# A change to a kernel

A Trainium2 kernel in raw Bass. Each change is traced through the code before it is run; then its result is given, and at the end why.

## The inputs

From the reference program:

~~~python
kernel_name = 'mk_gnn_resnorm_d4_gnn_r16_31a1ea'
~~~

The reference program's inputs, by name, type and shape:

~~~text
x: float32 [3125, 64]
src: int32 [103125]
dst: int32 [103125]
edge_attr_16: float32 [103125, 16]
edge_type_16: int32 [103125]
edge_type_4: int32 [103125]
edge_weight1: float32 [103125, 1]
L0_gnn_We: float32 [16, 64]
L0_gnn_be: float32 [64]
L0_gnn_W1: float32 [64, 64]
L0_gnn_b1: float32 [64]
L0_gnn_W2: float32 [64, 64]
L0_gnn_b2: float32 [64]
L1_gnn_We1: float32 [64, 128]
L1_gnn_as_e1: float32 [8, 16]
L1_gnn_ad_e1: float32 [8, 16]
L1_gnn_b_e1: float32 [128]
L1_gnn_bn1_g: float32 [128]
L1_gnn_bn1_b: float32 [128]
L1_gnn_We2: float32 [128, 256]
L1_gnn_as_e2: float32 [8, 32]
L1_gnn_ad_e2: float32 [8, 32]
L1_gnn_b_e2: float32 [32]
L1_gnn_Wd1: float32 [32, 128]
L1_gnn_as_d1: float32 [8, 16]
L1_gnn_ad_d1: float32 [8, 16]
L1_gnn_b_d1: float32 [128]
L1_gnn_bn2_g: float32 [128]
L1_gnn_bn2_b: float32 [128]
L1_gnn_Wd2: float32 [128, 512]
L1_gnn_as_d2: float32 [8, 64]
L1_gnn_ad_d2: float32 [8, 64]
L1_gnn_b_d2: float32 [64]
L2_gnn_W: float32 [4, 64, 64]
L2_gnn_b: float32 [4, 64]
L2_gnn_w_ih: float32 [192, 64]
L2_gnn_w_hh: float32 [192, 64]
L2_gnn_b_ih: float32 [192]
L2_gnn_b_hh: float32 [192]
L3_gnn_weight: float32 [16, 64, 64]
~~~

## The kernel

This version passes the check below. Parts that the changes do not touch are left out, as marked.

~~~python
from contextlib import ExitStack
import concourse.bass as bass
from concourse import mybir
ALU = mybir.AluOpType
ACT = mybir.ActivationFunctionType
AX = mybir.AxisListType.X
F32 = mybir.dt.float32
I32 = mybir.dt.int32
BF16 = mybir.dt.bfloat16
N, E, D = 3125, 103125, 64
NB = 25
NP = NB * 128
ACW = NP + 128
NS = 31
HALF = 50
NT = 806
NTP = 812
SP, SL = 116, 896
K = 13
# ... lines 20 to 24 left out
SW = 128 * NS
KG = 16
GR = [(c, min(KG, NT - c)) for c in range(0, NT, KG)]
NGR = len(GR)
SPL = 4064
class Sig:
    def __init__(self, sem, step=1):
        self.sem, self.step, self.sent, self.taken = sem, step, 0, 0
    def one(self):
        self.sent += self.step
        return self.sem, self.step
    def now(self):
        return self.sem, self.sent
    def next(self):
        self.taken += self.step
        return self.sem, self.taken
def build(nc, I, out):
    with ExitStack() as ctx:
        ctx.enter_context(nc.allow_non_contiguous_dma(reason="bias columns"))
        v, a, t, g, s = nc.vector, nc.scalar, nc.tensor, nc.gpsimd, nc.sync
        def sb(name, shape, dt=F32):
            return ctx.enter_context(nc.sbuf_tensor(name, shape, dt))
        def sig(name):
            return Sig(ctx.enter_context(nc.semaphore(name)))
        def dsig(name):
            return Sig(ctx.enter_context(nc.semaphore(name)), 16)
        def dram(name, shape, dt=F32):
            return nc.dram_tensor(name, shape, dt).ap()
        ps = [ctx.enter_context(nc.psum_tensor(f"ps{i}", [128, 512], F32)) for i in range(8)]
        V, A, T = sig("dve_done"), sig("act_done"), sig("pe_done")
        t2v, t2a, a2v = sig("pe_for_dve"), sig("pe_for_act"), sig("act_for_dve")
        const = sig("pool_consts")
        ident = sb("ident", [128, 128])
# ... lines 58 to 63 left out
        dst0 = sb("dst0", [128, 7], I32)
# ... lines 65 to 67 left out
        xT = pool[:, 0:NP]
        wl = pool[:, NP:NP + 1600]
        arena = pool[:, NP + 1600:NP + 1600 + 18716]
        ACC = sb("ACC", [128, 5 * SPL])
        acc4 = ACC[:, 0:4 * ACW].rearrange("p (i n) -> p i n", i=4)
# ... lines 73 to 96 stand in the diff
        brow = arena[0:1, 2000:2000 + NT]
        cb = arena[0:SP, 3000:3016]
        ws = arena[0:SP, 8000:8000 + SL]
# ... lines 100 to 124 left out
        mark = {}
# ... lines 126 to 136 left out
        def vector_scan(dst, src, back, init):
# ... lines 138 to 141 left out
            else:
                v.tensor_tensor_scan(out=dst, data0=ns[:, :], data1=src, initial=init,
# ... lines 144 to 150 stand in the diff
            v.wait_ge(*t2v.next())
            v.tensor_copy(er, ps[5][0:1, 0:SP]).then_inc(*V.one())
            v.memset(cr[:, SP - 1:SP] if back else cr[:, 0:1], 0.0).then_inc(*V.one())
# ... lines 154 to 293 left out
        def sync_multiplicity(gi):
# ... lines 295 to 302 left out
            if gi % 2 == 0:
                s.dma_start(cnt4[gi // 2][:, 0:2 * HALF * 128].rearrange("p (r c) -> p r c", r=8),
                            zero.unsqueeze(1).to_broadcast([128, 8, 1600])).then_inc(*filled.one())
        def tensor_prep():
            t.wait_ge(*const.now())
            t.wait_ge(*mark["brow"])
            for i, (lo, hi) in enumerate(HALVES):
                mm = t.matmul(ps[i][:, 0:hi - lo], ones[0:1, 0:128], brow[:, lo:hi], start=True, stop=True)
            mm.then_inc(*t2v.one())
            t.wait_ge(*mark["cb"])
# ... lines 313 to 319 stand in the diff
                t.wait_ge(*mark["carried", back])
                t.transpose(ps[6][0:SP, 0:1], cr, ident[0:1, 0:1]).then_inc(*t2v.one())
            t.wait_ge(*mark["ws"])
            for c0, m in ((0, 4), (4, 3)):
                for c in range(c0, c0 + m):
                    mm = t.transpose(ps[c0 // 4][:, SP * (c - c0):SP * (c - c0) + SP],
# ... lines 326 to 362 left out
        def vector_add_windows(gi, FA, o, added):
            regs = vector_windows(gi)
            for c, (k0, m) in enumerate(CHUNKS):
                bk = (NC_ * gi + c) % 6
                v.wait_ge(o["mm"].sem, NC_ * gi + c + 1)
                for i in range(m):
# ... lines 369 to 372 left out
                    add = v.tensor_tensor(out=win, in0=win, in1=ps[bk][0:FA, 128 * i:128 * i + 128], op=ALU.add)
# ... lines 374 to 378 left out
                    g.wait_ge(o["mm"].sem, NC_ * (gi - 1))
# ... lines 380 to 387 left out
                v.wait_ge(o["mm"].sem, NC_ * (gi - 1))
# ... lines 389 to 514 left out
                    a.wait_ge(o_l0["mm"].sem, NC_ * (gi - 1))
                a.wait_ge(*mark["l0_pre", gi])
                a.activation(mb[b][:, :, 0:64], gb0[b], ACT.Relu).then_inc(*o_l0["msg"].one())
        def tensor_l0():
            t.wait_ge(*w0.now())
            for gi in range(NG):
# ... lines 521 to 524 left out
                for k in range(K):
                    mm = t.matmul(ps[6 + k // 8][:, 64 * (k % 8):64 * (k % 8) + 64], ea[b][:, 128 * k:128 * k + 128],
                                  We, start=True, stop=True)
                mm.then_inc(*eam.one())
                t.wait_ge(o_l0["oh"].sem, gi + 1)
# ... lines 530 to 547 left out
        def gpsimd_l0():
            g.wait_ge(*lists.now())
            g.wait_ge(*mark["l0_ready"])
            gpsimd_gather(I["x"], srcT, gb0, arrived_l0, o_l0)
        vector_l0()
        scalar_l0()
# ... lines 554 to 559 stand in the diff
            v.wait_ge(*V.now())
# ... lines 561 to 565 left out
            v.wait_ge(*t2v.next())
# ... lines 567 to 593 left out
        def tensor_l0_end():
            t.wait_ge(*mark["cum"])
            for b in range(NB):
                mm = t.matmul(ps[7][:, b:b + 1], cum[:, 128 * b:128 * b + 128], onz[:, 0:1], start=True, stop=True)
# ... lines 598 to 604 left out
            for j, b0 in enumerate(range(0, NB, 8)):
                nb = min(8, NB - b0)
                if j >= 2:
                    t.wait_ge(*mark["mlp", j - 2])
                for b in range(b0, b0 + nb):
                    o = ps[2 + j % 2][:, D * (b - b0):D * (b - b0) + D]
                    t.matmul(o, xT[0:D, 128 * b:128 * b + 128], W2, start=True, stop=False)
                    mm = t.matmul(o, ones[0:1, 0:128], b2, start=False, stop=True)
                mm.then_inc(*t2v.one())
        vector_l0_end()
# ... lines 615 to 630 stand in the diff
        A5 = ACC[:, :].rearrange("p (i n) -> p i n", i=5)
        CHS = [(c, min(512, SW - c)) for c in range(0, SW, 512)]
        nsum = pool[:, 16300:16300 + ACW]
        def scatter_counts(c0, c1):
            for c in range(c0, c1):
                g.indirect_dma_start(
                    out=cnt_d, out_offset=bass.IndirectOffsetOnAxis(ap=cidx[:, c:c + 1], axis=0),
                    in_=cval[:, c:c + 1], in_offset=None).then_inc(*counted.one())
# ... lines 639 to 678 left out
        def vector_slot_nodes():
# ... lines 680 to 682 left out
            v.tensor_tensor(out=relS[:, 0:NS], in0=relS[:, 0:NS], in1=ps[6][:, 0:NS], op=ALU.subtract).then_inc(*V.one())
            v.wait_ge(*V.now())
        def tensor_slot_nodes():
            t.wait_ge(*tile_out.now())
            for b in range(NS):
                t.matmul(ps[7][:, b:b + 1], nrow[:, 128 * b:128 * b + 128], onec[0:1, 0:1], start=True, stop=True)
# ... lines 689 to 706 stand in the diff
            ini_d = dram(name + "_ini", (896, 8))
            sdt_d = edge_d.rearrange("(e q) h -> e (q h)", e=128)
            layer = "abcd".index(name)
            tm0, to0, tq0 = tile_mm.sent, tile_oh.sent, tile_out.sent
# ... lines 711 to 739 stand in the diff
                    v.tensor_tensor(out=pr, in0=w, in1=vec[0:kin, :], op=ALU.mult).then_inc(*V.one())
                    v.wait_ge(*V.now())
                    v.tensor_reduce(out=wa[:, 8 * k:8 * k + 8], in_=pr.rearrange("p (h c) -> p h c", h=8),
# ... lines 743 to 794 stand in the diff
                g.wait_ge(*mark["scores"])
# ... lines 796 to 822 stand in the diff
            half_no, before = {}, 0
            for gi in range(NGR):
                for c, n in halves(gi):
                    half_no[c] = before
                    before += 1
# ... lines 828 to 834 stand in the diff
            def vector_edge_scores(gi):
                b, (c, n) = gi % 2, GR[gi]
                k = c % RT
                v.wait_ge(gat_g[gi % 3].sem, g0[gi % 3] + 16 * sum(GR[x][1] for x in range(gi % 3, gi + 1, 3)))
                v.tensor_copy(sc[:, b, 0:8 * n].rearrange("p (k h) -> p k h", h=8),
                              gbr[:, k:k + n, 0:8]).then_inc(*packed.one())
            def vector_edge_logits(gi):
                b, (c, n) = gi % 2, GR[gi]
                r = 8 * n
                e, sg = et[0:r, b, :], seg[0:r, b, :]
                v.wait_ge(lists_g[b].sem, l0[b] + 32 * (gi // 2 + 1))
                v.wait_ge(eT.sem, et0 + gi + 1)
                v.tensor_tensor_scan(out=e, data0=sg[:, 0:128], data1=ps[7][0:r, 128:256], initial=iniT[0:r, gi:gi + 1],
                                     op0=ALU.add, op1=ALU.max).then_inc(*V.one())
                v.wait_ge(*V.now())
                v.tensor_tensor(out=e, in0=e, in1=ps[7][0:r, 0:128], op=ALU.add).then_inc(*V.one())
                v.wait_ge(*V.now())
                v.scalar_tensor_tensor(out=e, in0=e, scalar=0.2, in1=e, op0=ALU.mult, op1=ALU.max).then_inc(*V.one())
                v.wait_ge(*V.now())
                v.tensor_tensor_scan(out=fw[0:r, :], data0=sg[:, 0:128], data1=e, initial=-BIG, op0=ALU.add,
                                     op1=ALU.max).then_inc(*V.one())
                v.wait_ge(*V.now())
                v.tensor_tensor_scan(out=rv(ml[0:r, :]), data0=rv(sg[:, 1:129]), data1=rv(fw[0:r, :]), initial=-BIG,
                                     op0=ALU.add, op1=ALU.max).then_inc(*V.one())
                v.wait_ge(*V.now())
# ... lines 860 to 888 stand in the diff
                b, (c, n) = gi % 2, GR[gi]
# ... lines 890 to 910 stand in the diff
                for gi in range(NGR):
                    c, n = GR[gi]
                    _, regs = nc.values_load_multi_w_load_instructions(
                        dstT[0:1, c:c + n], engines=[mybir.EngineType.Activation], min_val=0, max_val=N,
# ... lines 915 to 926 stand in the diff
                t.transpose(ps[7][0:8 * n, 0:128], sc[:, b, 0:8 * n], ident[:, :]).then_inc(*eT.one())
            def tensor_turn_back(gi):
# ... lines 929 to 983 stand in the diff
                for gi in range(NGR):
                    b, (c, n) = gi % 2, GR[gi]
                    if gi >= 2:
                        s.wait_ge(logit.sem, lg0 + gi - 1)
                    s.dma_start(seg[:, b, :], seg_d[gi, :, :]).then_inc(*lists_g[b].one())
                    s.dma_start(sdl[:, b, 0:8 * n], sdt_d[:, 8 * c:8 * (c + n)]).then_inc(*lists_g[b].one())
# ... lines 990 to 1000 left out
            gpsimd_pass()
# ... lines 1002 to 1009 stand in the diff
                s.wait_ge(*wready.now())
                s.wait_ge(*slot_out.now())
                for j, o in ((1, negS), (0, conS), (2, lastS)):
# ... lines 1013 to 1020 stand in the diff
                v.tensor_tensor_scan(out=top, data0=negS[:, 0:SW], data1=m_, initial=-BIG, op0=ALU.add,
# ... lines 1022 to 1026 left out
                v.tensor_tensor(out=m_, in0=m_, in1=tops, op=ALU.subtract).then_inc(*V.one())
# ... lines 1028 to 1045 left out
            def scalar_shares():
                a.wait_ge(*mark["slot_x"])
                a.activation(Z[1][0:8, 0:SW], m_, ACT.Exp).then_inc(*a2v.one())
            def blocks(j):
                return range(4 * j, min(4 * j + 4, NS)) if 0 <= j < len(CHS) else ()
            def vector_merge():
                if layer == 0:
                    vector_slot_nodes()
                v.wait_ge(*V.now())
# ... lines 1055 to 1064 stand in the diff
                            v.wait_ge(slot_mm.sem, smm0 + b - 1)
                        v.tensor_tensor(out=shot[b % 2], in0=iota[:, :], in1=relS[:, b:b + 1].to_broadcast([128, 128]),
# ... lines 1067 to 1071 left out
            def vector_slot_add(b):
# ... lines 1073 to 1080 left out
                win = nsum[0:nout, bass.ds(held["regs"][b % 16], 128)]
# ... lines 1082 to 1095 left out
            def tensor_merge_slots():
                if layer == 0:
                    tensor_slot_nodes()
                t.wait_ge(*mark["shares"])
# ... lines 1100 to 1118 stand in the diff
                tensor_node(NS - 1)
            def vector_mean():
                if dst is not None:
                    v.wait_ge(gat_b.sem, b0_ + 16)
                    v.wait_ge(*slot_add.now())
# ... lines 1124 to 1146 stand in the diff
                v.wait_ge(*V.now())
                v.tensor_reduce(out=part, in_=x.rearrange("p (b n) -> p b n", b=25), axis=AX,
                                op=ALU.add).then_inc(*V.one())
                v.wait_ge(*V.now())
                v.tensor_reduce(out=p[:, 3:4], in_=part, axis=AX, op=ALU.add).then_inc(*V.one())
                v.wait_ge(*V.now())
                v.tensor_scalar(p[:, 3:4], p[:, 3:4], 1.0 / N, None, ALU.mult).then_inc(*V.one())
                v.wait_ge(*V.now())
                v.tensor_scalar(x, x, p[:, 3:4], None, ALU.subtract).then_inc(*V.one())
                v.wait_ge(*V.now())
                v.tensor_tensor(out=o, in0=x, in1=x, op=ALU.mult).then_inc(*V.one())
                v.wait_ge(*V.now())
                v.tensor_reduce(out=part, in_=o.rearrange("p (b n) -> p b n", b=25), axis=AX,
                                op=ALU.add).then_inc(*V.one())
                v.wait_ge(*V.now())
                v.tensor_reduce(out=p[:, 4:5], in_=part, axis=AX, op=ALU.add).then_inc(*V.one())
                v.wait_ge(*V.now())
                v.tensor_scalar(p[:, 4:5], p[:, 4:5], 1.0 / N, 1e-5, ALU.mult, ALU.add).then_inc(*V.one())
                mark["bn_var"] = V.now()
                v.wait_ge(*a2v.next())
                v.reciprocal(p[:, 5:6], p[:, 5:6]).then_inc(*V.one())
                v.wait_ge(*V.now())
                v.tensor_tensor(out=p[:, 5:6], in0=p[:, 5:6], in1=p[:, 1:2], op=ALU.mult).then_inc(*V.one())
                v.memset(xT[:, N:NP], 0.0).then_inc(*V.one())
                mark["bn_scale"] = V.now()
            def scalar_bn():
                a.wait_ge(*mark["bn_var"])
                a.activation(p[:, 5:6], p[:, 4:5], ACT.Sqrt).then_inc(*a2v.one())
                a.wait_ge(*mark["bn_scale"])
                a.activation(o, x, ACT.Relu, bias=p[:, 2:3], scale=p[:, 5:6]).then_inc(*A.one())
# ... lines 1177 to 1189 stand in the diff
        barrier()
        idx_in, w2 = dsig("idx_in"), dsig("w2_in")
        for dst_, src_ in ((ew, "ewT"), (idx16, "et16T")):
            s.dma_start(dst_, I[src_][:, :]).then_inc(*idx_in.one())
# ... lines 1194 to 1205 left out
        NR = len(ring)
# ... lines 1207 to 1340 left out
                t.wait_ge(o["oh"].sem, gi + 1)
# ... lines 1342 to 1519 left out
def kernel(**inputs):
# ... lines 1521 to 1532 left out
    rows = np.stack([dpad[t * 128:t * 128 + 130] for t in range(NGR * KG)])
    arr["dstR"] = np.repeat(rows.reshape(NGR, KG, 1, 130), 8, axis=2).reshape(NGR, 8 * KG, 130)
    nxt = rows[:NT, 2:].copy()
# ... lines 1536 to 1548 stand in the diff
    arr["et4T"] = lay_t(a["edge_type_4"])
# ... lines 1550 to 1574 left out
~~~

## The check

Each version is built for the chip and then run in the instruction-level simulator with its race detector on. The run must end, and the outputs must be finite and agree with the reference within bounds. A version can fail by a data race, a semaphore race, a deadlock, NaN or inf, wrong values, a read of memory that it has not written, or a refusal by the build. The simulator fills memory that was never written with NaN and refuses most reads of bytes that still belong to an earlier tile. The race detector takes semaphore waits and drains, with what follows from them, as order. Queue order serves between TensorE's matmuls and transposes, except in the row-tile case below; on another engine it does not order a compute instruction's write after an earlier compute instruction's read, whatever the distance. It also counts as data races, when nothing orders them, two engines on one PSUM bank and 32-partition quadrant, reads included; two matmuls from different row tiles of one tiling mode into one bank and quadrant; and two Pool instructions in which different Q7 cores both read or both write the same 16 partitions, the cores being counted from each operand's start partition. A wait on an engine's compute instruction covers its earlier compute instructions. Most reads of SBUF or PSUM bytes last written under another tensor's name are refused, padding included.

## Change 1, to the kernel above

~~~diff
--- before.py
+++ after.py
@@ -73,24 +73,23 @@
         acc = acc4[:, 0, :]
         wsT = sb("wsT", [128, NTP])
         sdn = sb("sdn", [128, NB, 8])
-        ssn = sb("ssn", [128, NB, 8])
         gates = acc4[0:D, 1, 0:1536]
         idx16 = acc4[:, 1, 1536:1536 + NT].bitcast(I32)
         ew = acc4[:, 1, 1536 + NT:1536 + 2 * NT]
-        cst = sb("cst_s", [128, 992])
-        hx = {16: cst[0:8, 0:128], 32: cst[0:8, 128:384], 64: cst[0:8, 384:896]}
-        sel = {32: cst[:, 896:928], 64: cst[:, 928:992]}
+        cst = sb("cst_s", [128, 1676])
+        hx = {16: cst[0:8, 0:144], 32: cst[0:8, 144:444], 64: cst[0:8, 444:1004]}
+        sel = {16: cst[:, 1004:1260], 32: cst[:, 1260:1356], 64: cst[:, 1356:1676]}
         endT = sb("endT", [128, NT])
-        small = sb("small", [128, 256])
+        small = sb("small", [128, 240])
         onec = sb("onec", [128, 1])
         cfl = sb("cfl", [SP, 2])
-        frow = sb("frow", [8, 2, SP])
+        aux = sb("aux", [128, 2 * SP])
+        frow = aux[0:8, :].rearrange("p (a q) -> p a q", a=2)
         node = sb("node", [128, NB], I32)
-        relS = sb("relS", [128, NS + 1])
-        winS = sb("winS", [1, NS + 1], I32)
-        first2 = sb("first2", [128, NB], I32)
-        fpair = sb("fpair", [128, NB, 2])
-        low = sb("low", [128, NB], I32)
+        relS = small[:, 208:240]
+        winS = aux[0:1, 100:132].bitcast(I32)
+        first2, low = aux[:, 0:NB].bitcast(I32), aux[:, NB:2 * NB].bitcast(I32)
+        fpair = aux[:, 50:100].rearrange("p (b k) -> p b k", k=2)
         ne = arena[0:SP, 9000:9000 + SL]
         dstS = arena[0:SP, 0:SL + 2].bitcast(I32)
         srcS = arena[0:SP, 4000:4000 + SL].bitcast(I32)
@@ -144,7 +143,7 @@
                                      op0=ALU.mult, op1=ALU.add).then_inc(*V.one())
         def vector_carry(ends, back):
             er, cr = small[0:1, 0:SP], small[0:1, SP:2 * SP]
-            res, cmp_ = small[0:SP, 240:241], small[0:SP, 248:249]
+            res, cmp_ = small[0:SP, 232:233], small[0:SP, 236:237]
             v.wait_ge(*V.now())
             v.tensor_copy(cmp_, ends).then_inc(*V.one())
             mark["ends", back] = V.now()
@@ -313,7 +312,7 @@
             for k in range(2):
                 mm = t.transpose(ps[2][0:8, SP * k:SP * (k + 1)], cb[:, 8 * k:8 * k + 8], ident[0:SP, 0:SP])
             mm.then_inc(*t2v.one())
-            cmp_, cr = small[0:SP, 248:249], small[0:1, SP:2 * SP]
+            cmp_, cr = small[0:SP, 236:237], small[0:1, SP:2 * SP]
             for back in (False, True):
                 t.wait_ge(*mark["ends", back])
                 t.transpose(ps[5][0:1, 0:SP], cmp_, ident[0:SP, 0:SP]).then_inc(*t2v.one())
@@ -554,6 +553,13 @@
         sync_l0()
         tensor_l0()
         gpsimd_l0()
+        L = "L1_gnn_"
+        gat_w = dsig("gat_w")
+        def sync_weights(kin, C, W_in, as_in, ad_in):
+            HC = 8 * C
+            s.dma_start(wl[0:kin, 0:HC], W_in[:, :]).then_inc(*gat_w.one())
+            for o, x in ((512, as_in), (1024, ad_in)):
+                s.dma_start(wl[:, o:o + HC], x.rearrange("h c -> (h c)").partition_broadcast(128)).then_inc(*gat_w.one())
         def vector_l0_end():
             v.wait_ge(*added_l0.now())
             v.memset(onz, 1.0).then_inc(*V.one())
@@ -615,16 +621,18 @@
         scalar_l0_end()
         tensor_l0_end()
         norm_and_transpose()
+        s.wait_ge(*mark["mlp", 3])
+        sync_weights(64, 16, I[L + "We1"], I[L + "as_e1"], I[L + "ad_e1"])
         barrier()
         packed, eT, mxT = sig("gat_packed"), sig("gat_eT"), sig("gat_maxT")
         logit, prob, wready = sig("gat_logit"), sig("gat_prob"), sig("gat_weighted")
         tile_mm, tile_oh, tile_out = sig("gat_tile_mm"), sig("gat_tile_oh"), sig("gat_tile_out")
         lists_g = [dsig("gat_lists0"), dsig("gat_lists1")]
-        gat_w, gat_d, gat_sc, gat_b = (dsig(f"gat_{x}") for x in ("w", "dd", "sc", "bias"))
+        gat_d, gat_sc, gat_b = (dsig(f"gat_{x}") for x in ("dd", "sc", "bias"))
         ini_in, ini_out, ini_back = dsig("gat_ini_in"), dsig("gat_ini_out"), dsig("gat_ini_back")
-        tab = [dsig(f"gat_table{j}") for j in range(4)]
+        tab = dsig("gat_table")
         gat_g = [dsig(f"gat_rows{j}") for j in range(3)]
-        slots_in = dsig("gat_slots_in")
+        slots_in, bn_in = dsig("gat_slots_in"), dsig("bn_in")
         flag_in, slot_out = dsig("flag_in"), dsig("slot_out")
         scale_mm, scaled, turned, turn_out = sig("gat_scale_mm"), sig("gat_scaled"), sig("gat_turned"), sig("gat_turn_out")
         slot_hot, slot_mm, slot_add = sig("gat_slot_hot"), sig("gat_slot_mm"), sig("gat_slot_add")
@@ -689,18 +697,26 @@
             mm = t.matmul(ps[6][:, 0:NS], ones[0:1, 0:128], nrow[:, 0:SW].rearrange("o (b c) -> o b c", c=128)[:, :, 0],
                           start=True, stop=True)
             mm.then_inc(*t2v.one())
-        def gat(name, kin, C, W_in, as_in, ad_in, dst):
+        PLANES = {16: (72, 2, 64), 32: (100, 3, 64), 64: (112, 5, 96)}
+        BK = (0, 1, 2, 3, 5, 6, 7)
+        STORES = ((0, 8), (8, 8), (16, 8), (24, 1))
+        def gat(name, kin, C, dst, following, bn):
             HC = 8 * C
             RW = HC + 8
-            na = HC // 128
+            M, NPL, MX = PLANES[C]
+            RS = M * NPL
+            mxc = M * (NPL - 1) + MX
             nout = 128 if dst is None else C
+            S, R = {16: (4, 3), 32: (2, 3), 64: (2, 2)}[C]
             w = wl[0:kin, 0:HC]
             av, dv = wl[:, 512:512 + HC], wl[:, 1024:1024 + HC]
             ht = dram(name + "_h", (NP, RW))
             dtb = dram(name + "_d", (NP, 8))
-            hb = [arena[:, j * RW:(j + 1) * RW] for j in range(4)]
-            pr = arena[0:kin, 4 * RW:4 * RW + HC]
-            wa = arena[0:kin, 4 * RW + HC:4 * RW + HC + 16]
+            hb = arena[:, 0:NB * RW].rearrange("p (b f) -> p b f", f=RW)
+            pr = arena[0:kin, NB * RW:NB * RW + HC]
+            wa = arena[0:kin, NB * RW + HC:NB * RW + HC + 16]
+            CB = 512 // HC
+            chunks = [(b0, min(CB, NB - b0)) for b0 in range(0, NB, CB)]
             sco = ps[4][:, 0:16 * NB].rearrange("p (b k) -> p b k", k=16)
             ini = small[:, 96:152].rearrange("p (j h) -> p j h", h=8)
             iniT = small[:, 152:208]
@@ -711,29 +727,29 @@
             pk0, et0, mx0, lg0, pb0, wr0 = (x.sent for x in (packed, eT, mxT, logit, prob, wready))
             sc_0, sd_0, tn0, to_0, hot0, smm0, sad0 = (
                 x.sent for x in (scale_mm, scaled, turned, turn_out, slot_hot, slot_mm, slot_add))
-            tab0 = [x.sent for x in tab]
             g0 = [x.sent for x in gat_g]
             l0 = [x.sent for x in lists_g]
-            w0_, d0_, sc0, b0_ = (x.sent for x in (gat_w, gat_d, gat_sc, gat_b))
-            ii0, io0, ib0 = ini_in.sent, ini_out.sent, ini_back.sent
+            d0_, sc0, b0_ = (x.sent for x in (gat_d, gat_sc, gat_b))
+            weights = gat_w.now()
+            ii0, io0, ib0, tab0 = ini_in.sent, ini_out.sent, ini_back.sent, tab.sent
             def sync_table():
-                s.dma_start(w, W_in[:, :]).then_inc(*gat_w.one())
-                s.dma_start(av, as_in.rearrange("h c -> (h c)").partition_broadcast(128)).then_inc(*gat_w.one())
-                s.dma_start(dv, ad_in.rearrange("h c -> (h c)").partition_broadcast(128)).then_inc(*gat_w.one())
                 if layer == 0:
                     sync_slot_map()
                 s.wait_ge(*mark["scores"])
                 s.dma_start(dtb.rearrange("(b p) h -> p b h", p=128), sdn[:, :, :]).then_inc(*gat_d.one())
-                for b in range(NB):
-                    s.wait_ge(*mark["row_s", b])
-                    s.wait_ge(*mark["row_h", b])
-                    s.dma_start(ht[128 * b:128 * b + 128, :], hb[b % 4]).then_inc(*tab[b % 4].one())
+                s.wait_ge(*mark["row_s"])
+                for b0, n in STORES:
+                    for i, (c0, m) in enumerate(chunks):
+                        if c0 < b0 + n and c0 + m > b0:
+                            s.wait_ge(*mark["row_h", i])
+                    s.dma_start(ht[128 * b0:128 * (b0 + n), :].rearrange("(b p) f -> p b f", p=128),
+                                hb[:, b0:b0 + n, :]).then_inc(*tab.one())
                 s.wait_ge(ini_in.sem, ii0 + 16 * 7)
                 s.dma_start(ini_d.rearrange("(j p) h -> p j h", p=128), ini).then_inc(*ini_out.one())
                 s.wait_ge(*ini_out.now())
                 s.dma_start(fw[0:56, :], ini_d.rearrange("(g k) h -> g (k h)", k=KG)).then_inc(*ini_back.one())
             def vector_table():
-                v.wait_ge(gat_w.sem, w0_ + 48)
+                v.wait_ge(*weights)
                 v.wait_ge(*V.now())
                 for k, vec in ((0, av), (1, dv)):
                     v.wait_ge(*V.now())
@@ -743,52 +759,51 @@
                                     axis=AX, op=ALU.add).then_inc(*V.one())
                 mark["wa"] = V.now()
                 v.wait_ge(*t2v.next())
-                v.tensor_copy(ssn[:, :, :], sco[:, :, 0:8]).then_inc(*V.one())
                 v.tensor_copy(sdn[:, :, :], sco[:, :, 8:16]).then_inc(*V.one())
                 mark["scores"] = V.now()
-                v.wait_ge(*V.now())
-                for b in range(NB):
-                    j = b % 4
-                    if b >= 4:
-                        v.wait_ge(tab[j].sem, tab0[j] + 16 * (b // 4))
-                    v.tensor_copy(hb[j][:, 0:8], ssn[:, b, :]).then_inc(*V.one())
-                    mark["row_s", b] = V.now()
-                    if b % 2:
+                v.tensor_copy(hb[:, :, 0:8], sco[:, :, 0:8]).then_inc(*V.one())
+                mark["row_s"] = V.now()
+                for i, (b0, n) in enumerate(chunks):
+                    if i % 2:
                         v.wait_ge(*t2v.next())
-                        v.tensor_copy(hb[j][:, 8:RW], ps[j][:, 0:HC]).then_inc(*V.one())
-                        mark["row_h", b] = V.now()
-                v.memset(ACC[:, 0:(na + 1) * SPL], 0.0).then_inc(*V.one())
+                        v.tensor_copy(hb[:, b0:b0 + n, 8:RW],
+                                      ps[BK[i % 7]][:, 0:n * HC].rearrange("p (b f) -> p b f", f=HC)).then_inc(*V.one())
+                        mark["row_h", i] = V.now()
+                v.memset(ACC[:, 0:NPL * SPL], 0.0).then_inc(*V.one())
                 mark["sums_zero"] = V.now()
-                for j in range(4):
-                    v.wait_ge(tab[j].sem, tab0[j] + 16 * len(range(j, NB, 4)))
-                v.memset(pm[:, :, :, :], 0.0).then_inc(*V.one())
+                v.wait_ge(tab.sem, tab0 + 16 * len(STORES))
+                if RS > RW + 8:
+                    v.memset(gbr[:, :, RW:RS], 0.0).then_inc(*V.one())
                 v.wait_ge(*t2v.next())
-                v.tensor_copy(iniT, ps[6][:, 0:56]).then_inc(*V.one())
+                v.tensor_copy(iniT, ps[4][:, 448:504]).then_inc(*V.one())
                 v.wait_ge(*V.now())
             def scalar_table():
-                for b in range(0, NB, 2):
-                    j = b % 4
-                    if b >= 4:
-                        a.wait_ge(tab[j].sem, tab0[j] + 16 * (b // 4))
-                    a.wait_ge(*t2a.next())
-                    a.activation(hb[j][:, 8:RW], ps[j][:, 0:HC], ACT.Copy).then_inc(*A.one())
-                    mark["row_h", b] = A.now()
+                for i, (b0, n) in enumerate(chunks):
+                    if i % 2 == 0:
+                        a.wait_ge(*t2a.next())
+                        a.activation(hb[:, b0:b0 + n, 8:RW],
+                                     ps[BK[i % 7]][:, 0:n * HC].rearrange("p (b f) -> p b f", f=HC),
+                                     ACT.Copy).then_inc(*A.one())
+                        mark["row_h", i] = A.now()
             def tensor_table():
-                t.wait_ge(gat_w.sem, w0_ + 48)
+                t.wait_ge(*weights)
                 t.wait_ge(*mark["wa"])
                 for b in range(NB):
                     mm = t.matmul(ps[4][:, 16 * b:16 * b + 16], xT[0:kin, 128 * b:128 * b + 128], wa,
                                   start=True, stop=True)
                 mm.then_inc(*t2v.one())
-                for b in range(NB):
-                    if b >= 4:
-                        t.wait_ge(*mark["row_h", b - 4])
-                    t.matmul(ps[b % 4][:, 0:HC], xT[0:kin, 128 * b:128 * b + 128], w, start=True,
-                             stop=True).then_inc(*(t2v if b % 2 else t2a).one())
-                for b in range(NB - 4, NB):
-                    t.wait_ge(*mark["row_h", b])
+                for i, (b0, n) in enumerate(chunks):
+                    if i >= 7:
+                        t.wait_ge(*mark["row_h", i - 7])
+                    for b in range(b0, b0 + n):
+                        mm = t.matmul(ps[BK[i % 7]][:, HC * (b - b0):HC * (b - b0 + 1)], xT[0:kin, 128 * b:128 * b + 128],
+                                      w, start=True, stop=True)
+                    mm.then_inc(*(t2v if i % 2 else t2a).one())
+                for i in range(max(len(chunks) - 7, 0), len(chunks)):
+                    t.wait_ge(*mark["row_h", i])
+                t.wait_ge(*mark["row_s"])
                 t.wait_ge(ini_back.sem, ib0 + 16)
-                t.transpose(ps[6][:, 0:56], fw[0:56, :], ident[0:56, 0:56]).then_inc(*t2v.one())
+                t.transpose(ps[4][:, 448:504], fw[0:56, :], ident[0:56, 0:56]).then_inc(*t2v.one())
             def gpsimd_table():
                 if layer == 0:
                     gpsimd_flags()
@@ -796,27 +811,29 @@
                 g.wait_ge(*mark["start"])
                 g.wait_ge(*zeroed.now())
                 for b in range(NB):
+                    if b == 8:
+                        g.wait_ge(gat_d.sem, d0_ + 16)
+                        for j in range(7):
+                            g.indirect_dma_start(out=ini[:, j, :], out_offset=None, in_=dtb,
+                                                 in_offset=bass.IndirectOffsetOnAxis(ap=dst0[:, j:j + 1], axis=0)
+                                                 ).then_inc(*ini_in.one())
                     rows = min(128, N + 1 - 128 * b)
                     g.indirect_dma_start(
                         out=edge_d, out_offset=bass.IndirectOffsetOnAxis(ap=start[0:rows, b:b + 1], axis=0),
                         in_=sdn[0:rows, b, :], in_offset=None).then_inc(*gat_sc.one())
-                g.wait_ge(gat_d.sem, d0_ + 16)
-                for j in range(7):
-                    g.indirect_dma_start(out=ini[:, j, :], out_offset=None, in_=dtb,
-                                         in_offset=bass.IndirectOffsetOnAxis(ap=dst0[:, j:j + 1], axis=0)
-                                         ).then_inc(*ini_in.one())
-            RT = 32 if na == 4 else 48
-            OHT = 24 if na == 4 else 32
-            o0 = RT * RW
+            RT = 32 if C == 64 else 48
+            OHT = 24 if C == 64 else 32
+            o0 = RT * RS
             o1 = o0 + OHT * 128
-            gbr = pool[:, 0:o0].rearrange("p (k f) -> p k f", f=RW)
+            gbr = pool[:, 0:o0].rearrange("p (k f) -> p k f", f=RS)
             ohr = pool[:, o0:o1].rearrange("p (k f) -> p k f", f=128)
-            pm = pool[:, o1:o1 + 1280].rearrange("p (b k f) -> p b k f", b=2, f=40)
-            et = pool[:, o1 + 1280:o1 + 1536].rearrange("p (b f) -> p b f", b=2)
-            sdl = pool[:, o1 + 1536:o1 + 1792].rearrange("p (b f) -> p b f", b=2)
-            seg = pool[:, o1 + 1792:o1 + 2050].rearrange("p (b f) -> p b f", b=2)
-            fw, ml = pool[:, o1 + 2050:o1 + 2178], pool[:, o1 + 2178:o1 + 2306]
-            sc = pool[:, o1 + 2306:o1 + 2562].rearrange("p (b f) -> p b f", b=2)
+            et = pool[:, o1:o1 + 256].rearrange("p (b f) -> p b f", b=2)
+            sdl = pool[:, o1 + 256:o1 + 512].rearrange("p (b f) -> p b f", b=2)
+            seg = pool[:, o1 + 512:o1 + 770].rearrange("p (b f) -> p b f", b=2)
+            fw, ml = pool[:, o1 + 770:o1 + 898], pool[:, o1 + 898:o1 + 1026]
+            sc = pool[:, o1 + 1026:o1 + 1282].rearrange("p (b f) -> p b f", b=2)
+            def set_of(tile):
+                return tile // S + 1
             def halves(gi):
                 c, n = GR[gi]
                 return [(c + k, min(8, n - k)) for k in range(0, n, 8)]
@@ -828,7 +845,7 @@
             def vector_edge_onehot(c, n):
                 h, k = half_no[c], c % OHT
                 if h >= OHT // 8:
-                    v.wait_ge(tile_mm.sem, tm0 + c - OHT + 8)
+                    v.wait_ge(tile_mm.sem, tm0 + set_of(c - OHT + 7))
                 v.tensor_tensor(out=ohr[:, k:k + n, :], in0=iota[:, :].unsqueeze(1).to_broadcast([128, n, 128]),
                                 in1=rel[:, c:c + n].unsqueeze(2).to_broadcast([128, n, 128]),
                                 op=ALU.is_equal).then_inc(*tile_oh.one())
@@ -860,29 +877,32 @@
                 v.tensor_tensor(out=e, in0=e, in1=ml[0:r, :], op=ALU.subtract).then_inc(*logit.one())
             def vector_edge_weights(gi):
                 b, (c, n) = gi % 2, GR[gi]
-                if gi >= 2:
-                    v.wait_ge(tile_mm.sem, tm0 + GR[gi - 1][0])
+                rows = gbr[:, c % RT:c % RT + n, :]
                 v.wait_ge(mxT.sem, mx0 + gi + 1)
-                v.tensor_tensor(out=pm[:, b, 0:n, 0:8], in0=ps[7][:, 256:256 + 8 * n].rearrange("p (k h) -> p k h", h=8),
+                v.tensor_tensor(out=rows[:, :, 0:8], in0=ps[6][:, 0:8 * n].rearrange("p (k h) -> p k h", h=8),
                                 in1=wsT[:, c:c + n].unsqueeze(2).to_broadcast([128, n, 8]), op=ALU.mult).then_inc(*V.one())
-                v.tensor_tensor(out=pm[:, b, 0:n, 32:40],
-                                in0=ps[7][:, 384:384 + 8 * n].rearrange("p (k h) -> p k h", h=8),
+                v.tensor_tensor(out=rows[:, :, mxc:mxc + 8],
+                                in0=ps[6][:, 128:128 + 8 * n].rearrange("p (k h) -> p k h", h=8),
                                 in1=endT[:, c:c + n].unsqueeze(2).to_broadcast([128, n, 8]), op=ALU.mult).then_inc(*V.one())
                 v.wait_ge(*V.now())
                 for c1, m in halves(gi):
-                    k, j = c1 % RT, c1 - c
-                    gv = gbr[:, k:k + m, 8:RW].rearrange("p k (h c) -> p k h c", h=8)
-                    v.tensor_tensor(out=gv, in0=gv, in1=pm[:, b, j:j + m, 0:8].unsqueeze(3).to_broadcast([128, m, 8, C]),
+                    j = c1 - c
+                    gv = rows[:, j:j + m, 8:RW].rearrange("p k (h c) -> p k h c", h=8)
+                    v.tensor_tensor(out=gv, in0=gv, in1=rows[:, j:j + m, 0:8].unsqueeze(3).to_broadcast([128, m, 8, C]),
                                     op=ALU.mult).then_inc(*wready.one())
+            def vector_edge_prepare(gi):
+                hs = halves(gi)
+                vector_edge_scores(gi)
+                vector_edge_onehot(*hs[0])
+                vector_edge_logits(gi)
+                if len(hs) > 1:
+                    vector_edge_onehot(*hs[1])
             def vector_pass():
+                vector_edge_prepare(0)
                 for gi in range(NGR):
-                    hs = halves(gi)
-                    vector_edge_scores(gi)
-                    vector_edge_onehot(*hs[0])
-                    vector_edge_logits(gi)
-                    if len(hs) > 1:
-                        vector_edge_onehot(*hs[1])
                     vector_edge_weights(gi)
+                    if gi + 1 < NGR:
+                        vector_edge_prepare(gi + 1)
                     if layer == 0:
                         vector_slot_map(gi)
             def scalar_exp(gi):
@@ -890,21 +910,30 @@
                 e = et[0:8 * n, b, :]
                 a.wait_ge(logit.sem, lg0 + gi + 1)
                 a.activation(e, e, ACT.Exp).then_inc(*prob.one())
+            def planes(tile):
+                st, k = tile // S, tile % S
+                if C == 16:
+                    return [ps[2 * (st % R) + k // 2][0:M, 256 * (k % 2):256 * (k % 2) + 256]]
+                if C == 32:
+                    return [ps[2 * (st % R) + k][0:M, 0:384]]
+                return [ps[2 * (st % R) + k][0:M, 0:512], ps[4 + st % R][0:M, 128 * k:128 * k + 128]]
             def scalar_slots(tile, reg):
-                a.wait_ge(tile_mm.sem, tm0 + tile + 1)
-                if tile:
-                    a.wait_ge(tile_out.sem, tq0 + tile)
-                win = A5[:, :, tile:SPL]
-                if na < 4:
-                    a.activation(win[:, 0:na + 1, bass.ds(reg, 128)],
-                                 ps[tile % 7][:, 0:128 * (na + 1)].rearrange("p (i c) -> p i c", c=128),
-                                 ACT.Copy).then_inc(*tile_out.one())
+                last = tile % S == S - 1 or tile == NT - 1
+                if tile % S == 0:
+                    a.wait_ge(tile_mm.sem, tm0 + set_of(tile))
+                    if tile:
+                        a.wait_ge(tile_out.sem, tq0 + set_of(tile) - 1)
                 else:
-                    a.activation(win[:, 0:4, bass.ds(reg, 128)],
-                                 ps[tile % 4][:, 0:512].rearrange("p (i c) -> p i c", c=128), ACT.Copy).then_inc(*A.one())
-                    a.activation(win[0:40, 4, bass.ds(reg, 128)], ps[4 + tile % 3][0:40, 0:128],
-                                 ACT.Copy).then_inc(*tile_out.one())
                     a.wait_ge(*A.now())
+                win = A5[0:M, :, tile:SPL]
+                pl = planes(tile)
+                if C == 64:
+                    a.activation(win[:, 0:4, bass.ds(reg, 128)], pl[0].rearrange("p (i c) -> p i c", c=128),
+                                 ACT.Copy).then_inc(*A.one())
+                    a.activation(win[:, 4, bass.ds(reg, 128)], pl[1], ACT.Copy).then_inc(*(tile_out if last else A).one())
+                else:
+                    a.activation(win[:, 0:NPL, bass.ds(reg, 128)], pl[0].rearrange("p (i c) -> p i c", c=128),
+                                 ACT.Copy).then_inc(*(tile_out if last else A).one())
             def scalar_pass():
                 a.wait_ge(*mark["sums_zero"])
                 scalar_exp(0)
@@ -915,12 +944,10 @@
                         skip_runtime_bounds_check_because="dstT is clamped to 0..N when it is loaded")
                     for k in range(n):
                         scalar_slots(c + k, regs[k])
-                        if k == 10:
+                        if k == 7 and gi + 1 < NGR:
                             scalar_exp(gi + 1)
             def tensor_turn_scores(gi):
                 b, (c, n) = gi % 2, GR[gi]
-                if gi:
-                    t.wait_ge(wready.sem, wr0 + half_no[GR[gi - 1][0]] + 1)
                 t.wait_ge(lists_g[b].sem, l0[b] + 32 * (gi // 2 + 1))
                 t.transpose(ps[7][0:8 * n, 128:256], sdl[:, b, 0:8 * n], ident[:, :])
                 t.wait_ge(packed.sem, pk0 + gi + 1)
@@ -929,55 +956,52 @@
                 b, (c, n) = gi % 2, GR[gi]
                 r = 8 * n
                 t.wait_ge(logit.sem, lg0 + gi + 1)
-                t.transpose(ps[7][:, 384:384 + r], ml[0:r, :], ident[0:r, 0:r])
+                t.transpose(ps[6][:, 128:128 + r], ml[0:r, :], ident[0:r, 0:r])
                 t.wait_ge(prob.sem, pb0 + gi + 1)
-                t.transpose(ps[7][:, 256:256 + r], et[0:r, b, :], ident[0:r, 0:r]).then_inc(*mxT.one())
-            def tensor_tile(gi, k):
-                b, tile = gi % 2, GR[gi][0] + k
-                if k % 8 == 0:
+                t.transpose(ps[6][:, 0:r], et[0:r, b, :], ident[0:r, 0:r]).then_inc(*mxT.one())
+            def tensor_tile(tile):
+                if tile % 8 == 0:
                     t.wait_ge(wready.sem, wr0 + half_no[tile] + 1)
                     t.wait_ge(tile_oh.sem, to0 + half_no[tile] + 1)
-                ring_ = 7 if na < 4 else 3
-                if tile >= ring_:
-                    t.wait_ge(tile_out.sem, tq0 + tile - ring_ + 1)
-                fb = ps[tile % 7] if na < 4 else ps[tile % 4]
-                db = ps[tile % 7][0:40, 128 * na:128 * na + 128] if na < 4 else ps[4 + tile % 3][0:40, 0:128]
-                oh = ohr[:, tile % OHT, :]
-                for i in range(na):
-                    t.matmul(fb[:, 128 * i:128 * i + 128], gbr[:, tile % RT, 8 + 128 * i:136 + 128 * i], oh,
-                             start=True, stop=True)
-                t.matmul(db, pm[:, b, k, :], oh, start=True, stop=True).then_inc(*tile_mm.one())
+                if tile % S == 0 and tile >= R * S:
+                    t.wait_ge(tile_out.sem, tq0 + set_of(tile) - R)
+                pl, oh = planes(tile), ohr[:, tile % OHT, :]
+                for i in range(NPL):
+                    o = pl[i // 4][:, 128 * (i % 4):128 * (i % 4) + 128]
+                    mm = t.matmul(o, gbr[:, tile % RT, M * i:M * i + M], oh, start=True, stop=True)
+                if tile % S == S - 1 or tile == NT - 1:
+                    mm.then_inc(*tile_mm.one())
             def tensor_pass():
                 tensor_turn_scores(0)
                 tensor_turn_back(0)
                 for gi in range(NGR):
-                    for k in range(GR[gi][1]):
-                        tensor_tile(gi, k)
-                        if k == 7:
-                            tensor_turn_scores(gi + 1)
-                        if k == 12:
+                    c, n = GR[gi]
+                    if gi + 1 < NGR:
+                        tensor_turn_scores(gi + 1)
+                    for k in range(n):
+                        tensor_tile(c + k)
+                        if k == 11 and gi + 1 < NGR:
                             tensor_turn_back(gi + 1)
             def gpsimd_pass():
-                for j in range(4):
-                    g.wait_ge(*tab[j].now())
+                g.wait_ge(*tab.now())
                 for gi in range(NGR):
                     c0, n = GR[gi]
                     for c in range(c0, c0 + n):
-                        if c >= RT:
-                            g.wait_ge(tile_mm.sem, tm0 + c - RT + 1)
+                        if c >= RT and c % S == 0:
+                            g.wait_ge(tile_mm.sem, tm0 + set_of(c - RT))
                         g.indirect_dma_start(
-                            out=gbr[:, c % RT, :], out_offset=None, in_=ht,
+                            out=gbr[:, c % RT, 0:RW], out_offset=None, in_=ht,
                             in_offset=bass.IndirectOffsetOnAxis(ap=srcT[:, c:c + 1], axis=0)).then_inc(*gat_g[gi % 3].one())
-                    if layer == 3:
-                        scatter_counts(390 + 6 * gi, 396 + 6 * gi)
+                        if layer == 3:
+                            scatter_counts(180 + 566 * c // NT, 180 + 566 * (c + 1) // NT)
+                g.wait_ge(*tile_out.now())
                 if layer < 3:
-                    scatter_counts(130 * layer, 130 * layer + 130)
+                    scatter_counts(60 * layer, 60 * layer + 60)
                 else:
-                    scatter_counts(390 + 6 * NGR, NT)
+                    scatter_counts(746, NT)
             def sync_pass():
                 s.wait_ge(gat_sc.sem, sc0 + 16 * NB)
-                for x in tab:
-                    s.wait_ge(*x.now())
+                s.wait_ge(*tab.now())
                 if layer == 0:
                     for x in fseg_out:
                         s.wait_ge(*x.now())
@@ -1002,8 +1026,8 @@
             Z = [pool[:, 4064 * j:4064 * (j + 1)] for j in range(4)]
             ybuf = [pool[:, 19700 + 128 * j:19828 + 128 * j] for j in range(2)]
             shot = [pool[:, 19956 + 128 * j:20084 + 128 * j] for j in range(2)]
-            negS, conS, lastS = Z[0][32:40, 0:SW + 1], Z[0][0:8, 0:SW + 1], Z[3][0:8, 0:SW]
-            m_, den = A5[32:40, na, 0:SW], A5[0:8, na, 0:SW]
+            negS, conS, lastS = Z[0][MX:MX + 8, 0:SW + 1], Z[0][0:8, 0:SW + 1], Z[3][0:8, 0:SW]
+            m_, den = A5[MX:MX + 8, NPL - 1, 0:SW], A5[0:8, 0, 0:SW]
             si0 = slots_in.sent
             def sync_slots():
                 s.wait_ge(*tile_mm.now())
@@ -1013,8 +1037,14 @@
                     s.dma_start(o, slot_d[j, 0:o.shape[1]].partition_broadcast(8)).then_inc(*slots_in.one())
                 if dst is not None:
                     s.dma_start(small[0:C, 0:1], dst[1].unsqueeze(1)).then_inc(*gat_b.one())
+                else:
+                    for j, x in enumerate(bn):
+                        s.dma_start(small[:, j:j + 1], x.unsqueeze(1)).then_inc(*bn_in.one())
+                s.wait_ge(*mark["shares"])
+                if following is not None:
+                    sync_weights(*following)
             def vector_slots():
-                top, tops, wgt, tot = Z[1][32:40, 0:SW], Z[2][32:40, 0:SW], Z[1][0:8, 0:SW], Z[2][0:8, 0:SW]
+                top, tops, wgt, tot = Z[1][MX:MX + 8, 0:SW], Z[2][MX:MX + 8, 0:SW], Z[1][0:8, 0:SW], Z[2][0:8, 0:SW]
                 v.wait_ge(*tile_out.now())
                 v.wait_ge(slots_in.sem, si0 + 48)
                 v.memset(nsum[:, :], 0.0).then_inc(*V.one())
@@ -1055,10 +1085,10 @@
                 for j in range(len(CHS) + 1):
                     if j < len(CHS):
                         c, w_ = CHS[j]
-                        for i in range(na):
-                            v.wait_ge(scale_mm.sem, sc_0 + j * na + i + 1)
-                            x = A5[:, i, c:c + w_]
-                            v.tensor_tensor(out=x, in0=x, in1=ps[(j * na + i) % 3][:, 0:w_],
+                        for i in range(NPL):
+                            v.wait_ge(scale_mm.sem, sc_0 + j * NPL + i + 1)
+                            x = A5[0:M, NPL - 1 - i, c:c + w_]
+                            v.tensor_tensor(out=x, in0=x, in1=ps[(j * NPL + i) % 3][0:M, 0:w_],
                                             op=ALU.mult).then_inc(*scaled.one())
                     for b in blocks(j - 1):
                         if b >= 2:
@@ -1100,19 +1130,19 @@
                 for j in range(len(CHS) + 1):
                     if j < len(CHS):
                         c, w_ = CHS[j]
-                        for i in range(na):
-                            n = j * na + i
+                        for i in range(NPL):
+                            n, p = j * NPL + i, NPL - 1 - i
                             if n >= 3:
                                 t.wait_ge(scaled.sem, sd_0 + n - 2)
-                            t.matmul(ps[n % 3][:, 0:w_], hx[C][:, 128 * i:128 * i + 128], den[:, c:c + w_], start=True,
+                            t.matmul(ps[n % 3][0:M, 0:w_], hx[C][:, M * p:M * p + M], den[:, c:c + w_], start=True,
                                      stop=True).then_inc(*scale_mm.one())
                     for b in blocks(j - 1):
-                        t.wait_ge(scaled.sem, sd_0 + na * j)
+                        t.wait_ge(scaled.sem, sd_0 + NPL * j)
                         if b >= 2:
                             t.wait_ge(turn_out.sem, to_0 + b - 1)
-                        for i in range(na):
-                            mm = t.matmul(ps[3 + b % 2][:, 0:nout], A5[:, i, 128 * b:128 * b + 128],
-                                          ident[:, :] if dst is None else sel[C], start=(i == 0), stop=(i == na - 1))
+                        for i in range(NPL):
+                            mm = t.matmul(ps[3 + b % 2][:, 0:nout], A5[0:M, i, 128 * b:128 * b + 128],
+                                          sel[C][0:M, nout * i:nout * i + nout], start=(i == 0), stop=(i == NPL - 1))
                         mm.then_inc(*turned.one())
                         if b:
                             tensor_node(b - 1)
@@ -1124,23 +1154,20 @@
                     v.tensor_scalar(dst[0][0:C, 0:NP], nsum[0:C, 0:NP], 0.125, small[0:C, 0:1], ALU.mult,
                                     ALU.add).then_inc(*V.one())
             vector_slots()
+            sync_slots()
             scalar_shares()
             vector_merge()
             scalar_merge()
             tensor_merge_slots()
-            sync_slots()
             vector_mean()
             for e in (v, a, t, g, s):
                 e.wait_ge(*slot_add.now())
             barrier()
-        bn_in = dsig("bn_in")
-        def batchnorm(b_in, g_in, bb_in):
+        def batchnorm():
             p = small[:, 0:8]
             part = small[:, 16:41]
             x = nsum[:, 0:N]
             o = xT[:, 0:N]
-            for j, src in enumerate((b_in, g_in, bb_in)):
-                s.dma_start(p[:, j:j + 1], src.unsqueeze(1)).then_inc(*bn_in.one())
             def vector_bn():
                 v.wait_ge(*bn_in.now())
                 v.tensor_scalar(x, x, p[:, 0:1], None, ALU.add).then_inc(*V.one())
@@ -1177,13 +1204,14 @@
             vector_bn()
             scalar_bn()
             barrier()
-        L = "L1_gnn_"
-        gat("a", 64, 16, I[L + "We1"], I[L + "as_e1"], I[L + "ad_e1"], None)
-        batchnorm(I[L + "b_e1"], I[L + "bn1_g"], I[L + "bn1_b"])
-        gat("b", 128, 32, I[L + "We2"], I[L + "as_e2"], I[L + "ad_e2"], (xT, I[L + "b_e2"]))
-        gat("c", 32, 16, I[L + "Wd1"], I[L + "as_d1"], I[L + "ad_d1"], None)
-        batchnorm(I[L + "b_d1"], I[L + "bn2_g"], I[L + "bn2_b"])
-        gat("d", 128, 64, I[L + "Wd2"], I[L + "as_d2"], I[L + "ad_d2"], (xT, I[L + "b_d2"]))
+        gat("a", 64, 16, None, (128, 32, I[L + "We2"], I[L + "as_e2"], I[L + "ad_e2"]),
+            (I[L + "b_e1"], I[L + "bn1_g"], I[L + "bn1_b"]))
+        batchnorm()
+        gat("b", 128, 32, (xT, I[L + "b_e2"]), (32, 16, I[L + "Wd1"], I[L + "as_d1"], I[L + "ad_d1"]), None)
+        gat("c", 32, 16, None, (128, 64, I[L + "Wd2"], I[L + "as_d2"], I[L + "ad_d2"]),
+            (I[L + "b_d1"], I[L + "bn2_g"], I[L + "bn2_b"]))
+        batchnorm()
+        gat("d", 128, 64, (xT, I[L + "b_d2"]), None, None)
         vector_add_transposed()
         tensor_add_transposed(xT)
         norm_and_transpose()
@@ -1536,13 +1564,11 @@
     nxt[:, 127] = -1
     arr["dstN"] = nxt.T
     arr["dst0"] = pad(dpad[1::128], 896, N)[:896].reshape(7, 128).T
-    cst = np.zeros((128, 992), np.float32)
-    for o, c in ((0, 16), (128, 32), (384, 64)):
+    cst = np.zeros((128, 1676), np.float32)
+    for o, q, c, m, n in ((0, 1004, 16, 72, 128), (144, 1260, 32, 100, 32), (444, 1356, 64, 112, 64)):
         f = np.arange(8 * c)
-        cst[f // c, o + f] = 1
-    f = np.arange(128)
-    cst[f, 896 + f % 32] = 1
-    cst[f, 928 + f % 64] = 1
+        cst[f // c, o + 8 + f] = 1
+        cst[(8 + f) % m, q + n * ((8 + f) // m) + f % n] = 1
     arr["cst"] = cst
     arr["dstT"] = lay_t(a["dst"], N)
     arr["et4S"] = pad(a["edge_type_4"], SP * SL).reshape(SP, SL)
~~~

### Trace

1. The diff, in order.
- Buffers: `ssn` is dropped and `cst` grows from 992 to 1676 columns. `small` shrinks to 240, with `relS` at 208:240. `aux` (232 columns) carries `frow`, `winS`, `first2`, `low` and `fpair`.
- Carry: scratch moves to columns 232 and 236.
- Weights: `sync_weights` is loaded before the L0 barrier and later during the merges of layers a, b and c.
- Semaphores: one `tab` replaces four, and `bn_in` is created earlier.
- Table: `hb` holds all 25 blocks, seven banks `BK` take chunks, and four stores write `ht`.
- Pass: rows become planes of M columns inside `gbr`, `pm` goes, and `tile_mm`/`tile_out` count sets. Turn-back uses `ps[6]`.
- Merge: NPL planes of M rows with `sel` for every C.
- Host: `cst` is rebuilt.

2. Do columns collide in `small`? `cr` is 116:232, `res` 232, `cmp_` 236, `ini` 96:152, `iniT` 152:208 and `relS` 208:240. Batchnorm uses 0:8 and 16:41. `relS` must live at least from layer 0 to layer 3, and no printed line after its writer overwrites 208:240. In `aux`, `low` ends at 50, `fpair` at 100 and `winS` at 132. All overlap `frow`, whose uses are left out.

3. Does the host layout match? `hx`: 144, 300 and 560 columns, starting at 0, 144 and 444. `sel`: 2*128, 3*32 and 5*64 columns from 1004, 1260 and 1356, ending at 1676. Feature f sits at row column 8+f, so plane (8+f)//M and row (8+f)%M, which is what the host writes. The layouts agree.

4. Row planes. C=16: RS=144, RW=136, mxc=72+64=136, so no pad. C=32: RS=300, RW=264, mxc=264, and the pad 272:300 lies in the memset of 264:300. C=64: RS=560, RW=520, mxc=448+96=544, and the memset covers 520:560. No stationary column is unwritten. `m_` starts at partition 64 or 96, and `Z[1]`, `Z[2]` and `negS` start there too, so the two-input vector operations stay in one quadrant.

5. Pool extents. C=64: o0=17920, o1=20992, end 22274, below 23516. `hb` with `pr` and `wa` ends at 4800+13528=18328, while `fw` starts at 21762. C=16: `fw` starts at 11778 and `hb` with `pr` and `wa` ends at 8344. C=32: 19266 against 11400 plus 272. The DMA into `fw` meets no live `hb`. The pad memset lands on `xT`, `wl` and `hb`; `v.wait_ge(tab.sem, tab0 + 16 * len(STORES))` follows all stores, which follow every `row_h` and so every matmul. Closed.

6. Table banks. C=16 gives 7 chunks, C=32 gives 13 and C=64 gives 25. Chunk i waits for `row_h` i-7, and the tail waits for the last seven, so `ps[6]` and `ps[7]` are free before the pass. Does the transpose into `ps[4][:, 448:504]` meet the vector copy from `sco`? `t.wait_ge(*mark["row_s"])` closes it, and 25*16=400 stays below 448. `t2v` order is scores, odd chunks, transpose on both sides.

7. Pass banks. C=16: S=4, R=3, banks 0 to 5. C=32: S=2, R=3, banks 0 to 5. C=64: features in 0 to 3, last plane in 4 or 5. Set 0 needs no wait. At set R the wait is `set_of(tile) - R` = 1, so set 0 is evacuated. At C=64 set 10, the wait is 9, so sets 0 to 8 are out. The last tile is 805; 805%4=1 still signals through `tile == NT - 1`, giving 202 sets on both sides. ScalarE reads a bank only after its entire set is finished, so TensorE is not in that bank.

8. Is `ps[7]` overwritten early, now that the `wready` wait is gone? `turn_scores(gi+1)` follows `turn_back(gi)`, which waits for `logit` gi+1, and that instruction follows both vector reads. Is `ps[6]` overwritten early? `turn_back(gi+1)` runs after tile k=11. Tile k=8 waited for the second `wready` of gi, which follows the reads. `ml` and `fw` are rewritten in `prepare(gi+1)`, after `weights(gi)` waited for `mxT` gi+1. `et[b]` and `sc[b]` are covered by the same chain. Closed.

9. Deadlock. `turn_scores(gi+1)` comes before the tiles of gi and needs `packed` gi+2. That needs gathers of tiles up to 16gi+31, which with RT=32 need tile 16gi-1, already issued. The second one-hot half for C=64 waits for tile 16gi+7; the vector has already issued `packed`, `logit` and `wready`, so tiles 0 to 7 can run. `scalar_exp(gi+1)` after k=7 feeds `turn_back` after k=11, and the tile sets needed by then are ready: set 4..7 has signalled. The last group has 6 tiles and no successor. No cycle.

10. Ring reuse. The gather waits only at c%S==0. RT is a multiple of S, so `set_of(c - RT)` covers c to c+S-1. The one-hot wait `c-OHT+7` always ends a set. The removed `pm` wait is replaced by gather completion after `tile_mm`, because the weights now live in the gathered slot. Writing columns 0:8 follows the score copy through `packed`, `eT`, `logit` and `mxT`.

11. ScalarE windows. Overlapping windows must be ordered. Inside a set `a.wait_ge(*A.now())` orders them; across sets `tile_out` does, and the C=64 first copy on `A` is covered by the later instruction.

12. Merge. `den` is plane 0 rows 0:8, and scaling multiplies it by `hx` columns 0:8, which are zero. Is it consumed first? The plane order is NPL-1-i, so plane 0 is last in each chunk, and each vector write waits for its own `scale_mm`. TensorE has then read that chunk of `den` for all planes. The maximum rows become finite times zero, and `sel` has zeros there. Block matmuls wait for `NPL*j`. Closed.

13. Weight prefetch. `wl` is pool 3200:4800, over `Z[0]` and `Z[1]`. The load waits for `mark["shares"]`, and `sync_slots` is called after `vector_slots`. The line that sets this mark is left out, as are the homes of `nrow` and of the L0 scratch. `gat_w.now()` gives 48, 96, 144 and 192 for the four layers, matching three DMAs each. `bn_in` columns 0:3 are loaded before batchnorm waits.

14. Counts scatter: 0..180, then 180..746 by 566*c//806, then 746..806. Every column is covered once. The SBUF growth is 684-380=304 words, 1216 bytes; the total cannot be formed.

15. The riskiest access is the `wl` prefetch over `Z[0]`/`Z[1]`, closed by `s.wait_ge(*mark["shares"])` provided that mark ends their use. The set-counted PSUM rings close by `tile_out`. No printed line leads to a failure, so the forecast is a pass, with the left-out scratch placements as the remaining risk.

Verdict before the run: it passes the check (chance of passing: 71 in 100).

### Result

The version passed the check. It also gave the right result on a Trainium2 chip.

## Why change 1 passed

A near version failed with a data race:

~~~text
RaceCondition: Single-core race (core 0)
WRITE(pool) without proper synchronization with prior op READ(pool) which is PE instruction #3792, but this WRITE is only synchronized with PE instructions through #3791.
Prior Instruction I-31575 :  PE Matmult wait:S[dve_done]>=2095 out=[dt.float32@ps6_set:[[512, 128], [1, 256]]] in=[dt.float32@pool_set+3200:[[23516, 128], [1, 256]], dt.float32@pool_set+3072:[[23516, 128], [1, 128]]] start_tensor_calc=True stop_tensor_calc=True tile_size=(128, 128) tile_position=(0, 0)  update:S[pe_for_act]++1
[cut]
~~~

From that version to this one:

~~~diff
--- before.py
+++ after.py
@@ -732,5 +732,5 @@
             d0_, sc0, b0_ = (x.sent for x in (gat_d, gat_sc, gat_b))
             weights = gat_w.now()
-            ii0, io0, ib0 = ini_in.sent, ini_out.sent, ini_back.sent
+            ii0, io0, ib0, tab0 = ini_in.sent, ini_out.sent, ini_back.sent, tab.sent
             def sync_table():
                 if layer == 0:
@@ -772,5 +772,5 @@
                 v.memset(ACC[:, 0:NPL * SPL], 0.0).then_inc(*V.one())
                 mark["sums_zero"] = V.now()
-                v.wait_ge(*tab.now())
+                v.wait_ge(tab.sem, tab0 + 16 * len(STORES))
                 if RS > RW + 8:
                     v.memset(gbr[:, :, RW:RS], 0.0).then_inc(*V.one())
~~~

The tightest place is the pad memset `v.memset(gbr[:, :, RW:RS], 0.0)`. Its rows overlay `xT` and `wl` in `pool`, which TensorE still reads as it builds the table. For C=32, RS=300 exceeds RW+8=272, so the memset is issued; for C=16 it is not.

The line `v.wait_ge(tab.sem, tab0 + 16 * len(STORES))` asks for all four stores of this layer. These wait for every `row_h`, so for every table matmul.

The near version waited on `tab.now()`. `sync_table` reads `mark["scores"]`, which `vector_table` sets, so the vector code is traced first. `now()` then gives the count before this layer's stores, at C=32 the 64 of layer a, already reached.

The message fits. PE #3792 reads 256 columns at pool+3200 (`w`) and the block at 3072=24*128, and writes `ps6`: chunk 12, BK[5]=6. It signals `pe_for_act`, since 12 is even. The vector's own `t2v` waits reach only chunk 11, hence order "through #3791". The WRITE is unnamed; likely it is this memset.

The deciding rule comes from the code: `now()` returns what has been sent so far in trace order. The message supplies the missing order between engines.

The trace in hindsight. The forecast was right. Step 5 decided it: it quotes the `tab0 + 16 * len(STORES)` wait and follows it through `row_h` to every matmul. It does not say why the count is absolute, which is what the near version shows. The recounted pool ends, set counts, scatter ranges and the 1216-byte growth hold. Steps 2 and 13 rest on left-out lines: later users of `small` and the homes of `nrow`, and the line setting `mark["shares"]`. The simulator pass found no fault in those places. The chip run gave right results. Step 15 names the `wl` prefetch as riskiest; no run shows that place failing.

To carry over. When several semaphores are merged into one and a wait uses a count taken while the code is traced, check whether the increments it must cover have been traced yet. If not, the wait needs the base count plus the number expected, above all before a write over bytes another engine reads.
